# A change to a kernel

A Trainium2 kernel in raw Bass. Each change is traced through the code before it is run; then its result is given, and at the end why.

## The inputs

From the reference program:

~~~python
kernel_name = 'mk_macaron_d2_jaxref_r8_fcd4b0'
~~~

The reference program's inputs, by name, type and shape:

~~~text
L0_attn_x: float32 [16, 256, 128]
L0_attn_Wq: float32 [256, 128]
L0_attn_bq: float32 [256]
L0_attn_Wk: float32 [256, 128]
L0_attn_bk: float32 [256]
L0_attn_Wv: float32 [128, 128]
L0_attn_bv: float32 [128]
L0_attn_Wo: float32 [128, 128]
L0_attn_bo: float32 [128]
L0_attn_head_norm_w: float32 [16, 8]
L0_attn_lq1: float32 [16, 8]
L0_attn_lk1: float32 [16, 8]
L0_attn_lq2: float32 [16, 8]
L0_attn_lk2: float32 [16, 8]
L0_ffn_router_w: float32 [8, 128]
L0_ffn_experts_bias: float32 [8]
L0_ffn_w1: float32 [8, 128, 256]
L0_ffn_w3: float32 [8, 128, 256]
L0_ffn_w2: float32 [8, 256, 128]
L0_ffn_sw1: float32 [1, 128, 256]
L0_ffn_sw3: float32 [1, 128, 256]
L0_ffn_sw2: float32 [1, 256, 128]
L1_attn_q_w: float32 [128, 128]
L1_attn_k_w: float32 [128, 128]
L1_attn_v_w: float32 [128, 128]
L1_attn_o_w: float32 [128, 128]
L1_attn_cs_w1: float32 [32, 128]
L1_attn_cs_b1: float32 [32]
L1_attn_cs_w2: float32 [16, 32]
L1_attn_cs_b2: float32 [16]
L1_attn_decay_params: float32 [16, 8]
L1_ffn_ln_gamma: float32 [128]
L1_ffn_ln_beta: float32 [128]
L1_ffn_fc1_q: int32 [128, 512]
L1_ffn_fc1_scales: float32 [1, 512]
L1_ffn_fc1_bias: float32 [512]
L1_ffn_fc2_q: int32 [512, 128]
L1_ffn_fc2_scales: float32 [4, 128]
L1_ffn_fc2_bias: float32 [128]
~~~

## The kernel

This version passes the check below. Parts that the changes do not touch are left out, as marked.

~~~python
from contextlib import ExitStack
import numpy as np
import concourse.bass as bass
from concourse import mybir
F32 = mybir.dt.float32
F32R = mybir.dt.float32r
F16 = mybir.dt.float16
BF16 = mybir.dt.bfloat16
I32 = mybir.dt.int32
ALU = mybir.AluOpType
ACT = mybir.ActivationFunctionType
AX = mybir.AxisListType
P = 128
TG = 4
GN = TG * P
LN_EPS = 1e-5
REGION = 4096 + 256
# ... lines 18 to 23 stand in the diff
        self.nc, self.ctx, self.prefix = nc, ctx, prefix
        self.sems = []
# ... lines 26 to 29 left out
    def sem(self, name):
        sem = self.nc.alloc_semaphore(f"{self.prefix}_{name}")
        self.sems.append(sem)
        return sem
    def sb(self, name, shape, dt):
        return self.ctx.enter_context(self.nc.sbuf_tensor(f"{self.prefix}_{name}", shape, dt))
# ... lines 36 to 44 left out
        self.engine, self.sem, self.per_round = engine, sem, per_round
# ... lines 46 to 57 left out
class ExpertWeights:
    def __init__(self, nc, ctx, w, tiles):
        self.w = w
        D, E = w["router_T"].shape
        NE, H = E + 1, w["w1"].shape[2]
        NC = H // P
        nm = Names(nc, ctx, "exp")
# ... lines 65 to 69 left out
        self.router_lo = nm.sb("router_lo", [P, E], F16)
        self.rbias = nm.sb("rbias", [P, E], F32)
        self.ident_h = nm.sb("ident_h", [P, P], F16)
        self.earlier = nm.sb("earlier", [P, P], F16)
# ... lines 74 to 90 stand in the diff
        sp.dma_start(self.rbias[:], w["router_bias"].broadcast_to([P, E])).then_inc(self.consts_in, 16)
        sp.dma_start(self.before[:], w["earlier"]).then_inc(self.consts_in, 16)
# ... lines 93 to 98 stand in the diff
    NE = E + 1
    H = ew.up_hi.shape[3]
    NC = H // P
    NT = x.shape[1] - TG
    NG = NT // TG
    TB = 2 * TG
    BATCHES = [(0, 1), (1, 2)] + [(g, g + 2) for g in range(2, NG, 2)]
# ... lines 106 to 112 stand in the diff
        return slice(BATCHES[b][0] * TG, BATCHES[b][1] * TG)
    def size_of(b):
# ... lines 115 to 119 left out
    with ExitStack() as ctx:
        nm = Names(nc, ctx, tag)
# ... lines 122 to 124 left out
        stats = nm.sb("stats", [P, NT, 6], F32)
        mv = nm.sb("mv", [P, NT, 2], F32)
        var = nm.sb("var", [P, NT], F32)
# ... lines 128 to 134 stand in the diff
        equal = nm.sb("equal", [P, TB, E], F32)
        count = nm.sb("count", [P, TB, E], F32)
        going = nm.sb("going", [P, TB, E], F32)
        top = nm.sb("top", [P, 2, TB], F32)
        chosen = nm.sb("chosen", [P, 2, NT, E], F32)
# ... lines 140 to 153 stand in the diff
        upto = nm.sb("upto", [P, E], F32)
        all_one = nm.sb("all_one", [P, E], F32)
# ... lines 156 to 161 left out
        end_up = nm.sb("end_up", [P, 1], I32)
        pad_rows = nm.sb("pad_rows", [P, 2], I32)
        passed = nm.sb("passed", [P, SLOTS, E], F32)
        moved = nm.sb("moved", [P, SLOTS, E], F32)
# ... lines 166 to 179 stand in the diff
        o_ps = nm.ps("o_ps", [P, 2, 512], F32)
        r_ps = o_ps[:, 1, 0:NT * E].rearrange("p (t e) -> p t e", e=E)
        c_ps = o_ps[:, 1, NT * E:NT * E + 2 * (TB + 1) * E].rearrange("p (b t e) -> p b t e", b=2, e=E)
# ... lines 183 to 195 left out
        xn_hi = nm.sem("xn_hi")
        xn_lo = nm.sem("xn_lo")
# ... lines 198 to 203 left out
        scattered = nm.sem("scattered")
        gap_ready = nm.sem("gap_ready")
# ... lines 206 to 212 stand in the diff
        gT_in_psum = nm.sem("gT_in_psum")
        gT_ready = nm.sem("gT_ready")
# ... lines 215 to 218 left out
        hi_ready = nm.sem("hi_ready")
        lo_ready = nm.sem("lo_ready")
# ... lines 221 to 227 stand in the diff
        s_u = nm.sem("s_u")
        s_act = nm.sem("s_act")
# ... lines 230 to 236 left out
        def _(sp):
# ... lines 238 to 242 left out
                sp.dma_start(down[:, 0:E], w["w2"].rearrange("e (c p) d -> p e c d", p=P)).then_inc(down_in, 16)
                sp.dma_start(down[:, E], w["sw2"][0].rearrange("(c p) d -> p c d", p=P)).then_inc(down_in, 16)
# ... lines 245 to 270 stand in the diff
                pool.wait_ge(var_ready, g + 1)
                nc.gpsimd.tensor_tensor(rstd[:, g * TG:(g + 1) * TG], var[:, g * TG:(g + 1) * TG], neghalf[:, 0:TG],
                                        ALU.pow).then_inc(rstd_ready, 1)
            def scatter(g):
                batch = next(b for b in range(NB) if BATCHES[b][0] <= g < BATCHES[b][1])
                pool.wait_ge(rows_ready, batch + 1)
                pool.wait_ge(xn_lo, g + 1)
                for t in range(g * TG, (g + 1) * TG):
# ... lines 279 to 301 stand in the diff
                rstd_of(g)
            for g in range(NG):
                if g == NG - 1:
                    pads()
                scatter(g)
# ... lines 307 to 321 stand in the diff
                a.wait_ge(up_in[e], 32)
                nc.scalar.activation(ew.up_hi[:, e], up[:, e], ACT.Copy).then_inc(up_hi_done, 1)
            def normalise(g):
                a.wait_ge(shift_ready, g + 1)
                if g >= 2:
                    a.wait_ge(xn_lo, g - 1)
                for t in range(TG):
                    n = g * TG + t
                    last = nc.scalar.activation(xn[:, g % 2, t], x[:, n], ACT.Identity, bias=shift[:, n:n + 1], scale=rstd[:, n:n + 1])
# ... lines 331 to 337 stand in the diff
            def gate_tanh():
                a.wait_ge(gap_ready, NB)
# ... lines 340 to 347 left out
            def shared_high(g):
                for c in range(NC):
                    n = g * NC + c
                    a.wait_ge(s_h, n + 1)
                    if n >= HR:
                        a.wait_ge(s_done, (n - HR) // NC + 1)
                    nc.scalar.activation(h_hi[:, n % HR], h[:, c], ACT.Copy).then_inc(s_hi, 1)
# ... lines 355 to 377 left out
            for s in range(SLOTS + 3):
# ... lines 379 to 383 left out
                if s >= 3:
# ... lines 385 to 391 stand in the diff
                    if s >= HR:
                        a.wait_ge(y_in_psum, s - HR + 1)
                    nc.scalar.activation(h_hi[:, s % HR], h[:, s % 2], ACT.Copy).then_inc(hi_ready, 1)
            gate_tanh()
        @block.vector
        def _(dve):
            step = Steps(dve, dve_own, 0)
# ... lines 399 to 410 left out
            def shift_of(g):
                dve.wait_ge(rstd_ready, g + 1)
                tiles = slice(g * TG, (g + 1) * TG)
                nc.vector.scalar_tensor_tensor(shift[:, tiles], mv[:, tiles, 0], -1.0, rstd[:, tiles], ALU.mult,
                                               ALU.mult).then_inc(shift_ready, 1)
# ... lines 416 to 422 stand in the diff
                step(nc.vector.tensor_reduce(top[:, k, 0:n], values[:, 0:n], op=ALU.max, axis=AX.X))
                step(nc.vector.tensor_tensor(equal[:, 0:n], values[:, 0:n], top[:, k, 0:n].unsqueeze(2).broadcast_to([P, n, E]), ALU.is_equal))
                step(nc.vector.tensor_tensor_scan(count[:, 0:n].rearrange(flat), going[:, 0:n].rearrange(flat), equal[:, 0:n].rearrange(flat),
                                                  0.0, ALU.mult, ALU.add))
                step(nc.vector.scalar_tensor_tensor(chosen[:, k, tiles], count[:, 0:n], 1.0, equal[:, 0:n], ALU.is_equal, ALU.mult))
            def route(b):
                n, tiles = size_of(b), tiles_of(b)
                dve.wait_ge(logits_in_psum, BATCHES[b][1])
                step(nc.vector.tensor_tensor(logits[:, 0:n], r_ps[:, tiles], ew.rbias[:].unsqueeze(1).broadcast_to([P, n, E]), ALU.add))
                first_of_equals(0, logits, b)
                step(nc.vector.scalar_tensor_tensor(rest[:, 0:n], chosen[:, 0, tiles], LAST, logits[:, 0:n], ALU.mult, ALU.add))
# ... lines 434 to 439 stand in the diff
                step(nc.vector.tensor_tensor(base[:, 0:n], c_ps[:, b % 2, 0:n], run[:].unsqueeze(1).broadcast_to([P, n, E]), ALU.add))
                nc.vector.tensor_tensor(placed[:, :, 0:n], chosen[:, :, tiles], base[:, 0:n].unsqueeze(1).broadcast_to([P, 2, n, E]), ALU.mult)
                step(nc.vector.tensor_tensor(run[:], run[:], c_ps[:, b % 2, n], ALU.add))
                with nc.allow_low_precision(reason="whole numbers below 2**24"):
                    nc.vector.tensor_reduce(rows[:, :, tiles], placed[:, :, 0:n], op=ALU.add, axis=AX.X).then_inc(rows_ready, 1)
            def make_pads():
                step(nc.vector.tensor_tensor(ends[:], run[:], ew.pad_of[:, 0:E], ALU.mult))
                step(nc.vector.tensor_reduce(end[:], ends[:], op=ALU.add, axis=AX.X))
                place, spare = ew.pad_of[:, E:E + 1], ew.pad_of[:, E + 1:E + 2]
# ... lines 449 to 457 left out
            def make_tables():
# ... lines 459 to 466 left out
                step(nc.vector.tensor_tensor_scan(upto[:], all_one[:], slots_of[:], 0.0, ALU.mult, ALU.add))
                step(nc.vector.tensor_tensor(passed[:], slot_no, upto[:].unsqueeze(1).broadcast_to([P, SLOTS, E]), ALU.is_ge))
                with nc.allow_low_precision(reason="whole numbers below 2**24"):
                    nc.vector.tensor_reduce(expert_tab[:], passed[:], op=ALU.add, axis=AX.X)
# ... lines 471 to 484 stand in the diff
                step(nc.vector.tensor_scalar(gate[:, 1, 0:NT], tgap[:], -0.25, 0.25, ALU.mult, ALU.add))
            def split_low(e, n):
                dve.wait_ge(up_hi_done, n + 1)
                nc.vector.tensor_tensor(ew.up_lo[:, e], up[:, e], ew.up_hi[:, e], ALU.subtract).then_inc(up_split, 1)
            def split_down(part):
                dve.wait_ge(down_in, 32)
                step(nc.vector.tensor_copy(ew.down_hi[:, part], down[:, part]))
                nc.vector.tensor_tensor(ew.down_lo[:, part], down[:, part], ew.down_hi[:, part], ALU.subtract).then_inc(down_split, 1)
# ... lines 493 to 500 left out
            def shared_low(g):
                for c in range(NC):
                    n = g * NC + c
                    dve.wait_ge(s_hi, n + 1)
                    if n >= HR:
                        dve.wait_ge(s_done, (n - HR) // NC + 1)
                    nc.vector.tensor_tensor(h_lo[:, n % HR], h[:, c], h_hi[:, n % HR], ALU.subtract).then_inc(s_lo, 1)
            def shared_add(g):
                dve.wait_ge(s_done, g + 1)
                xs = x[:, g * TG:(g + 1) * TG].rearrange("p t d -> p (t d)")
                nc.vector.scalar_tensor_tensor(xs, o_ps[:, 0], 0.5, xs, ALU.mult, ALU.add).then_inc(s_added, 1)
            def keep_gT(s):
                dve.wait_ge(gT_in_psum, s + 1)
# ... lines 514 to 519 stand in the diff
            nc.vector.memset(either[:], 0.0)
            if first_layer:
                nc.vector.memset(ew.ones[:], 1.0)
            statistics(0)
            statistics(1)
# ... lines 525 to 532 stand in the diff
                nc.vector.tensor_tensor(ew.router_lo[:], ew.router[:], ew.router_hi[:], ALU.subtract).then_inc(router_split, 1)
# ... lines 534 to 539 left out
            for g in range(NG + 3):
# ... lines 541 to 561 left out
                if first_layer and g == 1:
# ... lines 563 to 589 stand in the diff
                nc.vector.engine_nop().then_inc(fetch_used, 1)
        @block.tensor
        def _(pe):
            def transpose_x(g):
                pe.wait_ge(xn_lo, g + 1)
                if g >= 2:
                    pe.wait_ge(xT_ready, g - 1)
# ... lines 597 to 603 stand in the diff
                if g >= 1:
# ... lines 605 to 648 left out
            def transpose_rows(s):
                pe.wait_ge(row_in[s % XR], 16 * (s // XR + 1))
                if s >= 2:
                    pe.wait_ge(gT_ready, s - 1)
                for part in range(2):
                    for j in range(J):
                        c0 = part * SLOT + j * P
# ... lines 656 to 674 left out
            def expert_down(s):
                e = experts.pop(s)
                pe.wait_ge(lo_ready, s + 1)
                if s >= 2:
                    pe.wait_ge(y_ready, s - 1)
# ... lines 680 to 688 left out
                last.then_inc(y_in_psum, 1)
            pe.wait_ge(router_split, 1) if first_layer else None
# ... lines 691 to 722 left out
            pe.wait_ge(y_ready, SLOTS)
class LaterWeights:
    def __init__(self, nc, ctx, w):
# ... lines 726 to 728 left out
        nm = Names(nc, ctx, "later")
# ... lines 730 to 741 left out
        D, QKV = w["wqkv"].shape
# ... lines 743 to 755 left out
    def load(self, sp):
        w = self.w
        sp.dma_start(self.wqkv[:], w["wqkv"]).then_inc(self.diff_in, 16)
        sp.dma_start(self.qkv_bias[:], w["qkv_bias"].broadcast_to(self.qkv_bias.shape)).then_inc(self.diff_in, 16)
        sp.dma_start(self.diff_wo[:], w["wo_T"]).then_inc(self.diff_in, 16)
        sp.dma_start(self.wo_bias[:], w["wo_bias"].broadcast_to([P, P])).then_inc(self.diff_in, 16)
# ... lines 762 to 765 left out
        sp.dma_start(self.lam_in[:], w["lam"].unsqueeze(0).broadcast_to(self.lam_in.shape)).then_inc(self.diff_in, 16)
        sp.dma_start(self.q1[:], w["fc1_q"]).then_inc(self.ffn_in, 16)
        sp.dma_start(self.s1[:], w["fc1_scales"].broadcast_to(self.s1.shape)).then_inc(self.ffn_in, 16)
        sp.dma_start(self.q2[:], w["fc2_q"].rearrange("(c p) d -> p c d", p=P)).then_inc(self.ffn_in, 16)
        sp.dma_start(self.s2[:], w["fc2_scales"].unsqueeze(0).broadcast_to(self.s2.shape)).then_inc(self.ffn_in, 16)
        sp.dma_start(self.cols[:], w["ffn1_cols"]).then_inc(self.ffn_in, 16)
        sp.dma_start(self.bias2[:], w["fc2_bias"].broadcast_to([P, P])).then_inc(self.ffn_in, 16)
# ... lines 773 to 776 left out
        sp.dma_start(self.lin_rows[:], w["rows"]).then_inc(self.lin_in, 16)
# ... lines 778 to 783 left out
    nm = Names(nc, ctx, "deq")
# ... lines 785 to 820 left out
def quantized_ffn(nc, tag, x, ident, neghalf, made, w, out_tiles=None, stored=None):
    NC = w["hi1"].shape[1] // P
    NG = x.shape[1] // TG - 1
    with ExitStack() as ctx:
        nm = Names(nc, ctx, tag)
# ... lines 826 to 840 left out
        t_ps = nm.ps("t_ps", [P, GN], F32)
# ... lines 842 to 854 left out
        y_in_psum = nm.sem("y_in_psum")
        y_ready = nm.sem("y_ready")
# ... lines 857 to 862 left out
        def _(sp):
            if out_tiles is None:
                return
            for g in range(NG):
                sp.wait_ge(z_added, g + 1)
                tiles = slice(g * TG, (g + 1) * TG)
                sp.dma_start(out_tiles[:, tiles], x[:, tiles]).then_inc(stored, 16)
            sp.wait_ge(stored, 16 * NG)
        @block.gpsimd
        def _(pool):
# ... lines 873 to 878 left out
            def add_bias(g):
                pool.wait_ge(x_kept, g + 1)
                xs = x[:, g * TG:(g + 1) * TG]
# ... lines 882 to 895 left out
        def _(a):
            def high(g):
                a.wait_ge(hT_in_psum, g + 1)
                if g >= 2:
                    a.wait_ge(y_in_psum, (g - 1) * NC)
                nc.scalar.activation(hT_hi[:, g % 2], t_ps[:], ACT.Copy).then_inc(hT_hi_ready, 1)
            def silu(g, c):
                a.wait_ge(y_in_psum, g * NC + c + 1)
                if c == 0 and g >= 2:
                    a.wait_ge(z_ready, g - 1)
                nc.scalar.activation(y[:, g % 2, c], y_ps[:, c], ACT.Silu, bias=w["bias1"][:, c:c + 1]).then_inc(y_ready, 1)
# ... lines 907 to 923 left out
        def _(dve):
# ... lines 925 to 957 left out
            def low(g):
                dve.wait_ge(hT_hi_ready, g + 1)
                nc.vector.tensor_tensor(hT_lo[:, g % 2], t_ps[:], hT_hi[:, g % 2].bitcast(F32), ALU.subtract).then_inc(hT_ready, 1)
            def add_z(g):
                dve.wait_ge(z_ready, g + 1)
                dve.wait_ge(x_biased, g + 1)
                xs = x[:, g * TG:(g + 1) * TG].rearrange("p t d -> p (t d)")
                nc.vector.scalar_tensor_tensor(xs, z_ps[:, g % 2], 0.25, xs, ALU.mult, ALU.add).then_inc(z_added, 1)
# ... lines 966 to 990 left out
        def _(pe):
# ... lines 992 to 998 left out
            def up(g, c):
                if c == 0:
                    pe.wait_ge(hT_ready, g + 1)
                if g >= 1:
                    pe.wait_ge(y_ready, (g - 1) * NC + c + 1)
# ... lines 1004 to 1006 left out
                last.then_inc(y_in_psum, 1)
            def down(g):
                pe.wait_ge(y_ready, (g + 1) * NC)
# ... lines 1010 to 1025 left out
def diff_attention(nc, tag, x, ident, neghalf, made, later, ew):
# ... lines 1027 to 1030 left out
    NB = (x.shape[1] - TG) // 2
# ... lines 1032 to 1036 left out
    QKV = 3 * MAPS * HD - MAPS * HD // 2
    W2 = QKV // 2
# ... lines 1039 to 1045 stand in the diff
        rope_cos, rope_sin = later.rope_cos, later.rope_sin
        wqkv_hi = nm.sb("wqkv_hi", [P, QKV], F32R)
# ... lines 1048 to 1050 left out
        ident_h = nm.sb("ident_h", [P, P], F16)
# ... lines 1052 to 1059 left out
        xn = nm.sb("xn", [P, 2, P], F32)
# ... lines 1061 to 1089 left out
        if ew:
            yg = nm.sb("yg", [P, 2, 2, P], F32)
        fetched = nm.sem("fetched")
        fetch_added = nm.sem("fetch_added")
# ... lines 1094 to 1134 left out
        y_in_psum = nm.sem("y_in_psum")
# ... lines 1136 to 1142 left out
        def unit(u):
# ... lines 1144 to 1148 left out
        def _(sp):
            sp.wait_ge(packs_ready, 6)
            def turn(A, B, C, D, par):
# ... lines 1152 to 1155 left out
                for half in range(2):
                    wait_apart(sp, packT_ready, A * 4 + (4 if half else 1), made)
                    if C is not None:
                        wait_apart(sp, st_ready, C * STEPS + HALF * (half + 1), made)
# ... lines 1160 to 1165 stand in the diff
        @block.gpsimd
        def _(pool):
# ... lines 1168 to 1176 left out
            nc.gpsimd.memset(v[:], 0.0).then_inc(packs_ready, 1)
            nc.gpsimd.memset(k_one[:, 0].bitcast(F32), 0.0).then_inc(packs_ready, 1)
# ... lines 1179 to 1196 stand in the diff
                        pr = prob[:, u % RING].rearrange("p (m q) -> p m q", m=n)[:, :, 0:P]
                        nc.gpsimd.affine_select(out=pr, in_=pr, compare_op=ALU.is_ge, fill=0.0, base=0,
# ... lines 1199 to 1229 left out
        def _(a):
            a.wait_ge(lam_summed, 1)
            nc.scalar.activation(lam_exp[:], lam_sum[:], ACT.Exp).then_inc(lam_exped, 1)
            def turn(A, B, C, D, par):
                for u in range(STEPS):
                    if D is not None and u == 3:
                        a.wait_ge(pv_done, (D + 1) * PAIRS)
                        a.wait_ge(o_in_psum, D * 2 + 1)
                        nc.scalar.activation(oT[:, 0], ot_ps[:, 0], ACT.Copy).then_inc(oT_copied, 1)
                    if C is not None:
# ... lines 1240 to 1243 left out
                        if u == 1:
                            a.wait_ge(qmT_in_psum, C * 2 + 2)
                            nc.scalar.activation(qmT[:, par, :, 0:P], m16[1].rearrange("p (c q) -> p c q", q=P),
                                                 ACT.Copy).then_inc(qmT_ready, 1)
                        if u == 14:
# ... lines 1249 to 1251 left out
                            nc.scalar.activation(oT[:, 0], ot_ps[:, 0], ACT.Copy).then_inc(oT_copied, 1)
                    if D is not None:
                        if u == 13:
                            a.wait_ge(onT_in_psum, D + 1)
                            nc.scalar.activation(onT[:], m_ps[:, 0, 0:S], ACT.Copy).then_inc(onT_ready, 1)
                    if A is not None:
                        if u == 3:
                            a.wait_ge(xT_in_psum, A + 1)
                            nc.scalar.activation(xT_hi[:], m_ps[:, 0, 0:S], ACT.Copy).then_inc(xT_hi_ready, 1)
                        if u == 14:
# ... lines 1262 to 1266 left out
                            for j in range(2):
                                src = rot[:, j, 0:MAPS].unsqueeze(2).broadcast_to([P, MAPS, 2, HD])
                                dst = q_pack[:, par, j].rearrange("p m (r d) -> p m r d", d=2 * HD)[:, :, :, 0:HD]
                                nc.scalar.activation(dst, src, ACT.Copy).then_inc(pack_hi, 1)
                        if u == 15:
                            if not below(A, 1):
                                a.wait_ge(packT_in_psum, A * 4)
                            for j in range(2):
                                src = rot[:, j, MAPS:].unsqueeze(2).broadcast_to([P, MAPS, 2, HD])
                                dst = k_pack[:, j, :, 0:2 * HD].rearrange("p m (r d) -> p m r d", d=HD)
                                nc.scalar.activation(dst, src, ACT.Copy).then_inc(pack_hi, 1)
                        if u == 19:
# ... lines 1279 to 1282 left out
                            nc.scalar.activation(kT[:, 0:4], m16[0].rearrange("p (c q) -> p c q", q=S),
                                                 ACT.Copy).then_inc(packT_ready, 1)
                        if u in (20, 21):
                            j = u - 20
                            a.wait_ge(packT_in_psum, A * 4 + 2 + j)
                            nc.scalar.activation(qT[:, par, :, j * P:(j + 1) * P], m16[1 - j].rearrange("p (c q) -> p c q", q=P),
                                                 ACT.Copy).then_inc(packT_ready, 1)
                    if B is not None and u == 22:
                        a.wait_ge(qmT_in_psum, B * 2 + 1)
                        nc.scalar.activation(qmT[:, 1 - par, :, P:], m16[1].rearrange("p (c q) -> p c q", q=P),
                                             ACT.Copy).then_inc(qmT_ready, 1)
                    if A is not None and u == 23:
                        a.wait_ge(packT_in_psum, A * 4 + 4)
                        nc.scalar.activation(kT[:, 4:8], m16[0].rearrange("p (c q) -> p c q", q=S),
                                             ACT.Copy).then_inc(packT_ready, 1)
            turns(a, turn)
        @block.vector
        def _(dve):
# ... lines 1301 to 1318 left out
            nc.vector.tensor_reduce(lam_sum[:], lam_in[:, 0:2], op=ALU.add, axis=AX.X).then_inc(lam_summed, 1)
# ... lines 1320 to 1326 left out
            once(nc.vector.tensor_tensor(branch[:, :, 1], lam_exp[:, 1], lam_exp[:, 0], ALU.subtract))
            nc.vector.tensor_scalar(branch[:, :, 1], branch[:, :, 1], -LAMBDA_INIT, None, ALU.add).then_inc(prepared, 1)
            nc.vector.memset(q_pack[:].bitcast(F32), 0.0).then_inc(packs_ready, 1)
# ... lines 1330 to 1341 stand in the diff
                j, m0, n = (1, 2 * u, 2) if u < 16 else (0, 4 * (u - 16), 4)
                nc.vector.tensor_reduce(q_pack[:, par, j, m0:m0 + n, 3 * HD], s_ps[:, u % 2].rearrange("p (m k) -> p m k", m=n),
                                        op=ALU.max, axis=AX.X, negate=True).then_inc(max_ready, 1)
            def weigh(b, half):
# ... lines 1346 to 1352 left out
                nc.vector.tensor_tensor(weighted[:, :, 16 * half:16 * half + 16], om[:, :, :, 0:HD],
                                        inv[:].unsqueeze(3).broadcast_to([P, 2, 16, HD]), ALU.mult).then_inc(o_weighted, 1)
# ... lines 1355 to 1363 left out
            def turn(A, B, C, D, par):
                for u in range(STEPS):
# ... lines 1366 to 1374 left out
                    if ew and A is not None:
                        if u in (9, 14) and 1 <= A < NB - 1:
                            add_fetched(A, (u - 9) // 5)
                        if u == 20 and 1 <= A < NB - 1:
                            dve.wait_ge(fetch_added, A * 4)
                    if A is not None:
# ... lines 1381 to 1388 left out
                        if u == 3:
                            dve.wait_ge(xT_hi_ready, A + 1)
                            nc.vector.tensor_tensor(xT_lo[:], m_ps[:, 0, 0:S], xT_hi[:].bitcast(F32),
                                                    ALU.subtract).then_inc(xT_ready, 1)
# ... lines 1393 to 1422 left out
                    if D is not None:
# ... lines 1424 to 1432 left out
                        if u == 15:
                            dve.wait_ge(y_in_psum, D + 1)
                            xs = x[:, bass.ds(D * 2, 2)]
# ... lines 1436 to 1445 left out
            dve.wait_ge(x_added, 2 * NB)
# ... lines 1447 to 1612 left out
def linear_attention(nc, tag, x, ident, neghalf, made, later):
# ... lines 1614 to 1622 left out
    with ExitStack() as ctx:
        nm = Names(nc, ctx, tag)
        w_in, c_in, wo, cs2, b1, rows = later.lin_w, later.lin_c, later.lin_wo, later.lin_cs2, later.lin_b1, later.lin_rows
# ... lines 1626 to 1638 left out
        xn = nm.sb("xn", [P, TG, P], F32)
# ... lines 1640 to 1678 left out
        y_ready = nm.sem("y_ready")
# ... lines 1680 to 1682 left out
        def pairs(engine, group):
# ... lines 1684 to 1775 left out
        def _(dve):
# ... lines 1777 to 1792 left out
            def low(g, b):
                dve.wait_ge(xT_hi_ready, g + 1)
                nc.vector.tensor_tensor(xT_lo[:, b], tkq_ps[:], xT_hi[:, b].bitcast(F32), ALU.subtract).then_inc(xT_ready, 1)
# ... lines 1796 to 1811 left out
            nc.vector.tensor_scalar(half_b2[:], rows[:, 0:1], 0.5, None, ALU.mult).then_inc(prepared, 1)
# ... lines 1813 to 1820 left out
            def scan(g, b, f):
# ... lines 1822 to 1829 left out
                if not early(g, 1) or f >= STATES:
                    dve.wait_ge(y_ready, n + 1 - STATES)
                nc.vector.tensor_tensor_scan(state[:, f % STATES], lam_ps[:, b], kv[:, f % RING],
                                             0.0, ALU.mult, ALU.add).then_inc(state_ready, 1)
            def add_out(g, b):
                dve.wait_ge(y_used, (g + 1) * NF)
                xs = x[:, bass.ds(g * TG, TG)].rearrange("p t d -> p (t d)")
                nc.vector.tensor_tensor(xs, xs, o_ps[:, b], ALU.add).then_inc(x_added, 1)
# ... lines 1838 to 1859 left out
        def _(pe):
# ... lines 1861 to 1887 left out
            def output(g, b, f):
                pe.wait_ge(y_ready, g * NF + f + 1)
# ... lines 1890 to 1920 left out
def build(nc, phases, x_d, const, ins, out_d):
    T = x_d.shape[0] * x_d.shape[1] // P
    with ExitStack() as ctx:
        nm = Names(nc, ctx, "all")
# ... lines 1925 to 1934 left out
        with nc.Block() as block:
            @block.sync
            def _(sp):
                sp.dma_start(ident[:], const["ident"]).then_inc(experts.consts_in, 16)
                for q in range(4):
                    tiles = slice(q * T // 4, (q + 1) * T // 4)
                    sp.dma_start(x[:, tiles], x_tiles[:, tiles]).then_inc(x_in[q], 16)
                    if q == 0:
                        experts.load_consts(sp)
                if "a" not in phases:
                    sp.wait_ge(experts.consts_in, experts.CONSTS)
# ... lines 1946 to 1949 left out
            def _(dve):
                nc.vector.memset(neghalf[:], -0.5)
                nc.vector.memset(x[:, T:], 0.0).then_inc(made, 1)
# ... lines 1953 to 1967 left out
        else:
            with nc.Block() as block:
                @block.sync
                def _(sp):
                    sp.dma_start(out_tiles, x[:, 0:T]).then_inc(stored, 16)
                    sp.wait_ge(stored, 16)
_NAMES = ['L0_attn_x', 'L0_attn_Wq', 'L0_attn_bq', 'L0_attn_Wk', 'L0_attn_bk', 'L0_attn_Wv', 'L0_attn_bv', 'L0_attn_Wo', 'L0_attn_bo', 'L0_attn_head_norm_w', 'L0_attn_lq1', 'L0_attn_lk1', 'L0_attn_lq2', 'L0_attn_lk2', 'L0_ffn_router_w', 'L0_ffn_experts_bias', 'L0_ffn_w1', 'L0_ffn_w3', 'L0_ffn_w2', 'L0_ffn_sw1', 'L0_ffn_sw3', 'L0_ffn_sw2', 'L1_attn_q_w', 'L1_attn_k_w', 'L1_attn_v_w', 'L1_attn_o_w', 'L1_attn_cs_w1', 'L1_attn_cs_b1', 'L1_attn_cs_w2', 'L1_attn_cs_b2', 'L1_attn_decay_params', 'L1_ffn_ln_gamma', 'L1_ffn_ln_beta', 'L1_ffn_fc1_q', 'L1_ffn_fc1_scales', 'L1_ffn_fc1_bias', 'L1_ffn_fc2_q', 'L1_ffn_fc2_scales', 'L1_ffn_fc2_bias']
def layout(inputs):
# ... lines 1976 to 1979 left out
    d["router_T"] = a["L0_ffn_router_w"].T
    d["router_bias"] = a["L0_ffn_experts_bias"].reshape(1, -1)
    d["earlier"] = np.triu(np.ones((P, P), np.float32), 1)
    E = d["router_T"].shape[1]
# ... lines 1984 to 1991 stand in the diff
    d["wo_bias"] = a["L0_attn_bo"].reshape(1, -1)
    d["head_w"] = a["L0_attn_head_norm_w"].reshape(-1, 1)
    d["lam"] = np.stack([a["L0_attn_lq1"], a["L0_attn_lq2"], a["L0_attn_lk1"], a["L0_attn_lk2"]])
# ... lines 1995 to 2030 left out
~~~

## The check

Each version is built for the chip and then run in the instruction-level simulator with its race detector on. The run must end, and the outputs must be finite and agree with the reference within bounds. A version can fail by a data race, a semaphore race, a deadlock, NaN or inf, wrong values, a read of memory that it has not written, or a refusal by the build. The simulator fills memory that was never written with NaN and refuses most reads of bytes that still belong to an earlier tile. The race detector takes semaphore waits and drains, with what follows from them, as order. Queue order serves between TensorE's matmuls and transposes, except in the row-tile case below; on another engine it does not order a compute instruction's write after an earlier compute instruction's read, whatever the distance. It also counts as data races, when nothing orders them, two engines on one PSUM bank and 32-partition quadrant, reads included; two matmuls from different row tiles of one tiling mode into one bank and quadrant; and two Pool instructions in which different Q7 cores both read or both write the same 16 partitions, the cores being counted from each operand's start partition. A wait on an engine's compute instruction covers its earlier compute instructions. Most reads of SBUF or PSUM bytes last written under another tensor's name are refused, padding included.

## Change 1, to the kernel above

~~~diff
--- before.py
+++ after.py
@@ -18,6 +18,8 @@
 PAD = 16
 SLOT = 256
 SLOTS = 39
+ROW = 2 * P + 4
+NO_TOKEN = 1 << 20
 LAMBDA_INIT = 0.8 - 0.6
 class Names:
     def __init__(self, nc, ctx, prefix):
@@ -74,17 +76,20 @@
         self.ones = nm.sb("ones", [P, P], F16)
         self.region = nm.sb("region", [P, E], F32)
         self.slot_row = nm.sb("slot_row", [P, SLOTS], F32)
-        self.pad_of = nm.sb("pad_of", [P, E + 2], F32)
-        self.zeros = nm.sb("zeros", [P, PAD * 2 * P], F16)
-        self.y_rows = nm.sb("y_rows", [P, 2, tiles], I32)
+        self.pad_of = nm.sb("pad_of", [P, E + 3], F32)
+        self.zeros = nm.sb("zeros", [P, PAD * ROW], F16)
+        self.pair_row = nm.sb("pair_row", [P, tiles], F32)
+        self.own_row = nm.sb("own_row", [P, SLOTS, SLOT // P], F32)
         self.gate = nm.sb("gate", [P, 2, tiles], F32)
         self.router = nm.sb("router", [P, E], F32)
         self.before = nm.sb("before", [P, P], F32)
         self.consts_in = nm.sem("consts_in")
         rows = E * REGION + P * PAD + P
-        self.xs = nc.dram_tensor("exp_xs", [rows, 2 * P], F16, kind="Internal").ap()
-        self.ys = nc.dram_tensor("exp_ys", [SLOTS * SLOT, P], F32, kind="Internal").ap()
-    CONSTS = 7 * 16
+        pairs = 2 * P * tiles
+        self.xs = nc.dram_tensor("exp_xs", [rows, ROW], F16, kind="Internal").ap()
+        self.ys = nc.dram_tensor("exp_ys", [pairs + SLOTS * SLOT, P], F32, kind="Internal").ap()
+        self.results = self.ys[0:pairs].rearrange("(n p i) d -> p n i d", p=P, i=2)
+    CONSTS = 9 * 16
     def load_consts(self, sp):
         w, E = self.w, self.region.shape[1]
         sp.dma_start(self.router[:], w["router_T"]).then_inc(self.consts_in, 16)
@@ -93,6 +98,8 @@
         sp.dma_start(self.region[:], w["region"].broadcast_to([P, E])).then_inc(self.consts_in, 16)
         sp.dma_start(self.slot_row[:], w["slot_row"].broadcast_to([P, SLOTS])).then_inc(self.consts_in, 16)
         sp.dma_start(self.pad_of[:], w["pad_of"]).then_inc(self.consts_in, 16)
+        sp.dma_start(self.pair_row[:], w["pair_row"]).then_inc(self.consts_in, 16)
+        sp.dma_start(self.own_row[:], w["own_row"]).then_inc(self.consts_in, 16)
 def sorted_moe(nc, tag, x, ident, neghalf, made, ew, first_layer, fetched_here, x_in=None, later=None):
     w = ew.w
     E = ew.router_hi.shape[1]
@@ -106,7 +113,7 @@
     NB = len(BATCHES)
     J = SLOT // P
     XR, HR, YR = 8, 4, 4
-    HELD = 6
+    YG = 2 if first_layer else 4
     AHEAD = 4
     LAST = -3.0e38
     def tiles_of(b):
@@ -128,7 +135,8 @@
         rstd = nm.sb("rstd", [P, NT], F32)
         shift = nm.sb("shift", [P, NT], F32)
         xn = nm.sb("xn", [P, 2, TG, P], F32)
-        xh = nm.sb("xh", [P, NT, 2, P], F16)
+        xh = nm.sb("xh", [P, NT, ROW], F16)
+        xh_words = xh[:, :, 2 * P:].bitcast(F32)
         xT = nm.sb("xT", [P, NG, 2, GN], F16)
         logits = nm.sb("logits", [P, TB, E], F32)
         rest = nm.sb("rest", [P, TB, E], F32)
@@ -140,14 +148,11 @@
         either = nm.sb("either", [P, NB, TB + 1, E], F16)
         base = nm.sb("base", [P, TB, E], F32)
         placed = nm.sb("placed", [P, 2, TB, E], F32)
-        later_by = nm.sb("later_by", [P, E], F32)
-        shifted = nm.sb("shifted", [P, 2, NT, E], F32)
-        shift_by = nm.sb("shift_by", [P, 2, NT], F32)
         run = nm.sb("run", [P, E], F32)
         rows = nm.sb("rows", [P, 2, NT], I32)
         gap = nm.sb("gap", [P, NT], F32)
         tgap = nm.sb("tgap", [P, NT], F32)
-        y_rows, gate = ew.y_rows, ew.gate
+        gate = ew.gate
         n_of = nm.sb("n_of", [P, E], F32)
         filled = nm.sb("filled", [P, E, NT * P // SLOT], F32)
         slots_of = nm.sb("slots_of", [P, E], F32)
@@ -166,14 +171,17 @@
         slot_at = nm.sb("slot_at", [P, SLOTS], F32)
         row_tab = nm.sb("row_tab", [P, SLOTS], I32)
         expert_tab = nm.sb("expert_tab", [P, SLOTS], I32)
-        xg = nm.sb("xg", [P, XR, J, 2 * P], F16)
+        own_region = nm.sb("own_region", [P, SLOTS], F32)
+        place = nm.sb("place", [P, 2, J], F32)
+        dest = nm.sb("dest", [P, SLOTS, J], I32)
+        xg = nm.sb("xg", [P, XR, J, ROW], F16)
         xgT = nm.sb("xgT", [P, 2, 2, SLOT], F16)
         act = nm.sb("act", [P, 2, 512], F32)
         h = nm.sb("h", [P, 2, 512], F32)
         h_hi = nm.sb("h_hi", [P, HR, 512], F16)
         h_lo = nm.sb("h_lo", [P, HR, 512], F16)
         y_sb = nm.sb("y_sb", [P, YR, J, P], F32)
-        yg = nm.sb("yg", [P, 2, TG, 2, P], F32)
+        yg = nm.sb("yg", [P, YG, TG, 2, P], F32)
         t_ps = nm.ps("t_ps", [P, 2, 2 * GN], F16)
         g_ps = nm.ps("g_ps", [P, 2, 512], F32)
         u_ps = nm.ps("u_ps", [P, 2, 512], F32)
@@ -206,7 +214,7 @@
         tgap_ready = nm.sem("tgap_ready")
         tables_ready = nm.sem("tables_ready")
         pads_ready = nm.sem("pads_ready")
-        y_rows_ready = nm.sem("y_rows_ready")
+        dest_ready = nm.sem("dest_ready")
         zeroed = nm.sem("zeroed")
         spare_in = nm.sem("spare_in")
         row_in = [nm.sem(f"row_in{i}") for i in range(XR)]
@@ -221,7 +229,7 @@
         y_in_psum = nm.sem("y_in_psum")
         y_ready = nm.sem("y_ready")
         y_stored = [nm.sem(f"y_stored{i}") for i in range(YR)]
-        fetched = [nm.sem(f"fetched{i}") for i in range(2)]
+        fetched = [nm.sem(f"fetched{i}") for i in range(YG)]
         x_added = nm.sem("x_added")
         fetch_used = nm.sem("fetch_used")
         s_g = nm.sem("s_g")
@@ -245,26 +253,27 @@
             if later:
                 later.load(sp)
             if first_layer:
-                sp.wait_ge(zeroed, 1)
+                sp.wait_ge(zeroed, 2)
                 spare = ew.xs[E * REGION:E * REGION + P * PAD]
                 sp.dma_start(spare.rearrange("(p r) d -> p (r d)", p=P), ew.zeros[:]).then_inc(spare_in, 16)
             def fetch_rows(s):
                 row = sp.value_load(row_tab[0:1, s:s + 1], min_val=0, max_val=E * REGION + P * PAD - SLOT)
                 if s >= XR:
                     sp.wait_ge(gT_in_psum, s - XR + 1)
+                    sp.wait_ge(dest_ready, s - XR + 1)
                 sp.dma_start(xg[:, s % XR], ew.xs[bass.ds(row, SLOT)].rearrange("(j p) d -> p j d", p=P)).then_inc(row_in[s % XR], 16)
-            def store_rows(s):
-                sp.wait_ge(y_ready, s + 1)
-                sp.dma_start(ew.ys[s * SLOT:(s + 1) * SLOT].rearrange("(j p) d -> p j d", p=P), y_sb[:, s % YR]).then_inc(y_stored[s % YR], 16)
             sp.wait_ge(scattered, (2 * NT + 2) * 16)
             if first_layer:
                 sp.wait_ge(spare_in, 16)
             sp.wait_ge(tables_ready, 1)
-            for s in range(SLOTS + HELD):
-                if s < SLOTS:
-                    fetch_rows(s)
-                if s >= HELD:
-                    store_rows(s - HELD)
+            for s in range(SLOTS):
+                fetch_rows(s)
+            for i in range(YR):
+                sp.wait_ge(y_stored[i], 16 * J * len(range(i, SLOTS, YR)))
+            for k in range(fetched_here):
+                if k >= YG:
+                    sp.wait_ge(fetch_used, k - YG + 1)
+                sp.dma_start(yg[:, k % YG], ew.results[:, k * TG:(k + 1) * TG]).then_inc(fetched[k % YG], 16)
         @block.gpsimd
         def _(pool):
             def rstd_of(g):
@@ -279,23 +288,21 @@
                     for k in range(2):
                         nc.gpsimd.indirect_dma_start(
                             out=ew.xs, out_offset=bass.IndirectOffsetOnAxis(ap=rows[:, k, t:t + 1], axis=0),
-                            in_=xh[:, t].rearrange("p a d -> p (a d)"), in_offset=None).then_inc(scattered, 16)
+                            in_=xh[:, t], in_offset=None).then_inc(scattered, 16)
             def pads():
                 pool.wait_ge(pads_ready, 1)
                 for k, unit in enumerate((PAD, 1)):
                     nc.gpsimd.indirect_dma_start(
                         out=ew.xs.rearrange("(n r) d -> n (r d)", r=unit),
                         out_offset=bass.IndirectOffsetOnAxis(ap=pad_rows[:, k:k + 1], axis=0),
-                        in_=ew.zeros[:, 0:unit * 2 * P], in_offset=None).then_inc(scattered, 16)
-            def fetch(k):
-                if k >= 2:
-                    pool.wait_ge(fetch_used, k - 1)
-                for t in range(TG):
-                    for i in range(2):
-                        nc.gpsimd.indirect_dma_start(
-                            out=yg[:, k % 2, t, i], out_offset=None, in_=ew.ys,
-                            in_offset=bass.IndirectOffsetOnAxis(ap=y_rows[:, i, k * TG + t:k * TG + t + 1], axis=0),
-                        ).then_inc(fetched[k % 2], 16)
+                        in_=ew.zeros[:, 0:unit * ROW], in_offset=None).then_inc(scattered, 16)
+            def send(s):
+                pool.wait_ge(dest_ready, s + 1)
+                pool.wait_ge(y_ready, s + 1)
+                for j in range(J):
+                    nc.gpsimd.indirect_dma_start(
+                        out=ew.ys, out_offset=bass.IndirectOffsetOnAxis(ap=dest[:, s, j:j + 1], axis=0),
+                        in_=y_sb[:, s % YR, j], in_offset=None).then_inc(y_stored[s % YR], 16)
             if first_layer:
                 nc.gpsimd.memset(ew.zeros[:].bitcast(F32), 0.0).then_inc(zeroed, 1)
             for g in range(AHEAD):
@@ -307,15 +314,7 @@
                 for n in ahead_at(g):
                     rstd_of(n)
             for s in range(SLOTS):
-                pool.wait_ge(hi_ready, s + 1)
-                if s >= HR:
-                    pool.wait_ge(y_in_psum, s - HR + 1)
-                nc.gpsimd.tensor_tensor(h_lo[:, s % HR], h[:, s % 2], h_hi[:, s % HR], ALU.subtract).then_inc(lo_ready, 1)
-            for i in range(YR):
-                pool.wait_ge(y_stored[i], 16 * len(range(i, SLOTS, YR)))
-            pool.wait_ge(y_rows_ready, 1)
-            for k in range(fetched_here):
-                fetch(k)
+                send(s)
         @block.scalar
         def _(a):
             def split_high(e):
@@ -331,7 +330,7 @@
                 last.then_inc(xn_ready, 1)
             def high(g):
                 a.wait_ge(xn_ready, g + 1)
-                nc.scalar.activation(xh[:, g * TG:(g + 1) * TG, 0], xn[:, g % 2], ACT.Copy).then_inc(xn_hi, 1)
+                nc.scalar.activation(xh[:, g * TG:(g + 1) * TG, 0:P], xn[:, g % 2], ACT.Copy).then_inc(xn_hi, 1)
             def keep_xT(g):
                 a.wait_ge(xT_in_psum, g + 1)
                 nc.scalar.activation(xT[:, g].rearrange("p a n -> p (a n)"), t_ps[:, g % 2], ACT.Copy).then_inc(xT_ready, 1)
@@ -385,7 +384,7 @@
                     n = s - 3
                     a.wait_ge(y_in_psum, n + 1)
                     if n >= YR:
-                        a.wait_ge(y_stored[n % YR], 16 * (n // YR))
+                        a.wait_ge(y_stored[n % YR], 16 * J * (n // YR))
                     nc.scalar.activation(y_sb[:, n % YR].rearrange("p j d -> p (j d)"), o_ps[:, n % 2, 0:J * P], ACT.Copy).then_inc(y_ready, 1)
                 if s < SLOTS:
                     a.wait_ge(h_ready, s + 1)
@@ -416,7 +415,7 @@
             def low(g):
                 dve.wait_ge(xn_hi, g + 1)
                 tiles = slice(g * TG, (g + 1) * TG)
-                nc.vector.tensor_tensor(xh[:, tiles, 1], xn[:, g % 2], xh[:, tiles, 0], ALU.subtract).then_inc(xn_lo, 1)
+                nc.vector.tensor_tensor(xh[:, tiles, P:2 * P], xn[:, g % 2], xh[:, tiles, 0:P], ALU.subtract).then_inc(xn_lo, 1)
             def first_of_equals(k, values, b):
                 n, tiles = size_of(b), tiles_of(b)
                 flat = "p t e -> p (t e)"
@@ -434,6 +433,8 @@
                 first_of_equals(1, rest, b)
                 nc.vector.tensor_tensor(either[:, b, 0:n], chosen[:, 0, tiles], chosen[:, 1, tiles], ALU.add).then_inc(either_ready, 1)
                 nc.vector.tensor_tensor(gap[:, tiles], top[:, 0, 0:n], top[:, 1, 0:n], ALU.subtract).then_inc(gap_ready, 1)
+                step(nc.vector.tensor_tensor(rest[:, 0:n], chosen[:, 0, tiles], ew.region[:].unsqueeze(1).broadcast_to([P, n, E]), ALU.mult))
+                nc.vector.tensor_reduce(xh_words[:, tiles, 0], rest[:, 0:n], op=ALU.add, axis=AX.X)
             def place_rows(b):
                 n, tiles = size_of(b), tiles_of(b)
                 dve.wait_ge(ranks_in_psum, b + 1)
@@ -471,14 +472,8 @@
                 step(nc.vector.tensor_tensor(moved[:], passed[:], jump[:].unsqueeze(1).broadcast_to([P, SLOTS, E]), ALU.mult))
                 step(nc.vector.tensor_reduce(slot_at[:], moved[:], op=ALU.add, axis=AX.X))
                 step(nc.vector.tensor_tensor(slot_at[:], slot_at[:], ew.slot_row[:], ALU.add))
+                step(nc.vector.tensor_scalar(own_region[:], expert_tab[:], float(REGION), None, ALU.mult))
                 nc.vector.tensor_copy(row_tab[:], slot_at[:]).then_inc(tables_ready, 1)
-            def make_y_rows():
-                step(nc.vector.tensor_tensor(later_by[:], upto[:], slots_of[:], ALU.subtract))
-                step(nc.vector.tensor_tensor(later_by[:], later_by[:], ew.region[:], ALU.subtract))
-                step(nc.vector.tensor_tensor(shifted[:].rearrange("p k t e -> p (k t) e"), chosen[:].rearrange("p k t e -> p (k t) e"),
-                                             later_by[:].unsqueeze(1).broadcast_to([P, 2 * NT, E]), ALU.mult))
-                step(nc.vector.tensor_reduce(shift_by[:], shifted[:], op=ALU.add, axis=AX.X))
-                nc.vector.tensor_tensor(y_rows[:, :, 0:NT], rows[:], shift_by[:], ALU.add).then_inc(y_rows_ready, 1)
             def gates():
                 dve.wait_ge(tgap_ready, 1)
                 nc.vector.tensor_scalar(gate[:, 0, 0:NT], tgap[:], 0.25, 0.25, ALU.mult, ALU.add)
@@ -514,6 +509,16 @@
                 if s >= 2:
                     dve.wait_ge(u_ready, s - 1)
                 nc.vector.tensor_copy(xgT[:, s % 2].rearrange("p a n -> p (a n)"), t_ps[:, s % 2, 0:2 * SLOT]).then_inc(gT_ready, 1)
+            def address(s):
+                words = xg[:, s % XR, :, 2 * P:].bitcast(F32)
+                step(nc.vector.scalar_tensor_tensor(place[:, s % 2], words[:, :, 0], own_region[:, s:s + 1], words[:, :, 1],
+                                                    ALU.not_equal, ALU.add))
+                nc.vector.tensor_tensor(dest[:, s], place[:, s % 2], ew.own_row[:, s], ALU.min).then_inc(dest_ready, 1)
+            def slot_low(s):
+                dve.wait_ge(hi_ready, s + 1)
+                if s >= HR:
+                    dve.wait_ge(y_in_psum, s - HR + 1)
+                nc.vector.tensor_tensor(h_lo[:, s % HR], h[:, s % 2], h_hi[:, s % HR], ALU.subtract).then_inc(lo_ready, 1)
             nc.vector.memset(going[:, :, 1:], 1.0)
             nc.vector.memset(going[:, :, 0], 0.0)
             nc.vector.memset(all_one[:], 1.0)
@@ -525,8 +530,13 @@
             if first_layer:
                 dve.wait_ge(ew.consts_in, ew.CONSTS)
             nc.vector.tensor_copy(run[:], ew.region[:])
+            nc.vector.tensor_copy(xh_words[:, :, 1], ew.pair_row[:])
             shift_of(0)
             if first_layer:
+                dve.wait_ge(zeroed, 1)
+                pad_words = ew.zeros[:].bitcast(F32).rearrange("p (r w) -> p r w", w=ROW // 2)
+                nc.vector.memset(pad_words[:, :, P:P + 1], -1.0)
+                nc.vector.tensor_copy(pad_words[:, :, P + 1], ew.pad_of[:, E + 2:E + 3].broadcast_to([P, PAD])).then_inc(zeroed, 1)
                 nc.vector.tensor_copy(ew.earlier[:], ew.before[:])
                 nc.vector.tensor_copy(ew.ident_h[:], ident[:])
                 step(nc.vector.tensor_copy(ew.router_hi[:], ew.router[:]))
@@ -563,27 +573,29 @@
                     split_down(slice(E, NE))
                 if first_layer and g == NG:
                     split_down(slice(0, E))
-            make_y_rows()
             keep_gT(0)
+            address(0)
             for s in range(SLOTS):
                 if s + 1 < SLOTS:
                     keep_gT(s + 1)
+                    address(s + 1)
+                if s >= 1:
+                    slot_low(s - 1)
                 dve.wait_ge(act_ready, s + 1)
                 dve.wait_ge(u_ready, s + 1)
-                if s >= 2:
-                    dve.wait_ge(lo_ready, s - 1)
                 nc.vector.tensor_tensor(h[:, s % 2], act[:, s % 2], u_ps[:, s % 2], ALU.mult).then_inc(h_ready, 1)
+            slot_low(SLOTS - 1)
             gates()
             n_added = 0
             dve.wait_ge(s_added, NG)
             for k in range(fetched_here):
-                dve.wait_ge(fetched[k % 2], 16 * 2 * TG * (k // 2 + 1))
+                dve.wait_ge(fetched[k % YG], 16 * (k // YG + 1))
                 for i in range(2):
                     if i:
                         dve.wait_ge(x_added, n_added)
                     for t in range(TG):
                         n = k * TG + t
-                        last = nc.vector.scalar_tensor_tensor(x[:, n], yg[:, k % 2, t, i], gate[:, i, n:n + 1], x[:, n], ALU.mult, ALU.add)
+                        last = nc.vector.scalar_tensor_tensor(x[:, n], yg[:, k % YG, t, i], gate[:, i, n:n + 1], x[:, n], ALU.mult, ALU.add)
                         last.then_inc(x_added, 1)
                         n_added += 1
                 dve.wait_ge(x_added, n_added)
@@ -597,7 +609,7 @@
                 for part in range(2):
                     for t in range(TG):
                         c0 = part * GN + t * P
-                        last = nc.tensor.transpose(t_ps[:, g % 2, c0:c0 + P], xh[:, g * TG + t, part], ew.ident_h[:])
+                        last = nc.tensor.transpose(t_ps[:, g % 2, c0:c0 + P], xh[:, g * TG + t, part * P:(part + 1) * P], ew.ident_h[:])
                 last.then_inc(xT_in_psum, 1)
             def router_product(g):
                 pe.wait_ge(xT_ready, g + 1)
@@ -1039,7 +1051,6 @@
     SCALE = HD ** -0.5
     PACK = 32
     RMS_EPS = 1e-6
-    FETCH_AT = (17, 19, 21, 23)
     with ExitStack() as ctx:
         nm = Names(nc, ctx, tag)
         qkv_bias, wo_bias, head_w, lam_in = later.qkv_bias, later.wo_bias, later.head_w, later.lam_in
@@ -1160,6 +1171,10 @@
                     for r in range(4):
                         rows, ch = slice(32 * r, 32 * r + 32), slice(4 * half, 4 * half + 4)
                         sp.dma_start(k_one[rows, par, r, ch], kT[rows, ch]).then_inc(k_one_ready[half], 16)
+                if ew and A + 2 < NB:
+                    if A >= 1:
+                        sp.wait_ge(fetch_added, A * 4)
+                    sp.dma_start(yg[:], ew.results[:, 2 * A + 4:2 * A + 6]).then_inc(fetched, 16)
             turns(sp, turn)
             for half in range(2):
                 sp.wait_ge(k_one_ready[half], NB * 64)
@@ -1179,18 +1194,8 @@
             pool.wait_ge(packs_ready, 4)
             nc.gpsimd.memset(v[:, :, :, :, HD:HD + 1].rearrange("p a b c d -> p (a b c) d"), 1.0).then_inc(packs_ready, 1)
             nc.gpsimd.memset(k_pack[:, :, :, 3 * HD:3 * HD + 1].rearrange("p a b c -> p (a b) c"), 1.0).then_inc(packs_ready, 1)
-            def fetch(A, n):
-                if n == 0 and A >= 1:
-                    pool.wait_ge(fetch_added, A * 4)
-                i, t = divmod(n, 2)
-                tile = 2 * A + 4 + t
-                nc.gpsimd.indirect_dma_start(
-                    out=yg[:, i, t], out_offset=None, in_=ew.ys,
-                    in_offset=bass.IndirectOffsetOnAxis(ap=ew.y_rows[:, i, tile:tile + 1], axis=0)).then_inc(fetched, 16)
             def turn(A, B, C, D, par):
                 for u in range(STEPS):
-                    if ew and A is not None and A + 2 < NB and u in FETCH_AT:
-                        fetch(A, FETCH_AT.index(u))
                     if C is not None:
                         key, m0, n = unit(u)
                         wait_apart(pool, exp_ready, C * STEPS + u + 1, made)
@@ -1330,12 +1335,12 @@
             nc.vector.memset(k_pack[:].bitcast(F32), 0.0).then_inc(packs_ready, 1)
             def add_fetched(A, i):
                 if i == 0:
-                    dve.wait_ge(fetched, A * 64)
+                    dve.wait_ge(fetched, A * 16)
                 else:
                     dve.wait_ge(fetch_added, A * 4 - 2)
                 for t in range(2):
                     n = A * 2 + 2 + t
-                    nc.vector.scalar_tensor_tensor(x[:, n], yg[:, i, t], ew.gate[:, i, n:n + 1], x[:, n],
+                    nc.vector.scalar_tensor_tensor(x[:, n], yg[:, t, i], ew.gate[:, i, n:n + 1], x[:, n],
                                                    ALU.mult, ALU.add).then_inc(fetch_added, 1)
             def maxima(B, u, par):
                 dve.wait_ge(s_ready, B * STEPS + u + 1)
@@ -1984,8 +1989,11 @@
     d["region"] = (np.arange(E, dtype=np.float32) * REGION).reshape(1, -1)
     d["slot_row"] = (np.arange(SLOTS, dtype=np.float32) * SLOT).reshape(1, -1)
     p = np.arange(P)
+    T = d["x"].shape[0] * d["x"].shape[1]
     d["pad_of"] = np.concatenate([p[:, None] // PAD == np.arange(E), p[:, None] % PAD,
-                                  E * REGION + P * PAD + p[:, None]], axis=1).astype(np.float32)
+                                  E * REGION + P * PAD + p[:, None], np.full((P, 1), NO_TOKEN)], axis=1).astype(np.float32)
+    d["pair_row"] = (2 * np.arange(T, dtype=np.float32)).reshape(-1, P).T
+    d["own_row"] = (2 * T + np.arange(SLOTS * SLOT, dtype=np.float32)).reshape(SLOTS, -1, P).transpose(2, 0, 1)
     d["wqkv"] = np.concatenate([a["L0_attn_Wq"], a["L0_attn_Wk"], a["L0_attn_Wv"]], axis=0).T
     d["qkv_bias"] = np.concatenate([a["L0_attn_bq"], a["L0_attn_bk"], a["L0_attn_bv"]]).reshape(1, -1)
     d["wo_T"] = a["L0_attn_Wo"].T
~~~

### Trace

1. Hunks in order.
- Constants: `ROW = 260` halves, `NO_TOKEN = 1<<20`.
- ExpertWeights: `pad_of` gains a column, `zeros` becomes 16 x 260, `pair_row` and `own_row` replace `y_rows`, `xs` rows widen, `ys` becomes `pairs` + 9984 rows with a `results` view, and `CONSTS` becomes 9*16.
- `YG` replaces `HELD`; `xh` rows carry two F32 words; the shift buffers go; `own_region`, `place`, `dest` appear; `xg` widens; `yg` is `YG` deep; `dest_ready` is new.
- SP: waits `zeroed` 2, drops the stores, waits `y_stored`, loads `yg` plainly.
- Pool: scatters whole rows, `send` replaces `fetch`, the `h_lo` work leaves.
- ACT: slices, and `16 * J` counts.
- DVE: words in `route`, `own_region`, `address`, `slot_low`, padding words, loop order.
- PE: a slice of `xh`.
- diff_attention: the fetch moves from Pool to SP, `yg` is indexed `[t, i]`.
- `layout`: new constants.

2. Constants count. `ident` plus router, rbias, before, region, slot_row and pad_of make the old 7; pair_row and own_row make 9. `pad_of` has E + 1 + 1 + 1 columns, matching `[P, E + 3]`. The wait `ew.CONSTS` precedes the copies from `pair_row` and `pad_of`.

3. Row arithmetic. `pair_row[p, n] = 2*(128n + p)`, and `results` uses "(n p i)", so row 2*(128n+p)+i. These agree. `own_row[p, s, j] = 2T + 256s + 128j + p`, the last being 2T + 9983, inside `pairs + SLOTS * SLOT` when `pairs = 2*P*tiles` equals 2T. The construction with `tiles` is left out; 39 slots and a region of 4096 + 256 rows suit T = 4096 and 32 tiles, and the pair_row DMA needs the same equality.

4. Address formula. `place` = (word0 != own_region) + word1. For a token whose first choice is expert e, word0 = e*4352 = own_region in e's slot, giving i = 0; in its second expert's slot i = 1. Padding has word0 = -1 and word1 = 1048576, so `ALU.min` picks `own_row`. A spare slot has `expert_tab` = E and reads only padding rows, so it also lands on `own_row`. All values are exact in fp32. Every (token, i) pair is written once, and no index repeats in one DMA.

5. Padding bytes. Does anything read `zeros` before its words are set? Pool's memset raises `zeroed` to 1; DVE waits for 1, writes word 128 and word 129 of each 130-word row, and the second instruction raises it to 2. SP waits 2. Pool's `pads()` waits `pads_ready`, which DVE raises later in its own stream, so that wait covers both writes. `zeros[:, 0:unit * ROW]` is one or sixteen full rows, matching the destination view.

6. Token words in `xh`. Word 1 is copied before any routing. Word 0 comes from `tensor_reduce(xh_words[:, tiles, 0], ...)` with no increment. `scatter` waits `rows_ready` for the batch, raised by DVE in `place_rows` after that reduce, so it is covered. The halves written by ACT and DVE are different bytes. Rows are 520 bytes, so the F32 view starts at byte 512 of each row, 4-byte aligned.

7. Reuse of `rest` in `route`. The new product overwrites `rest` after `first_of_equals(1, rest, b)`, whose steps waited past its reads. The unstepped reduce then reads `rest`; the next batch's write to it follows several steps, which cover it. `expert_tab` is written unstepped, but `step(... moved ...)` lies between it and the `own_region` read. The body of Steps is left out; its use in `first_of_equals` depends on it waiting for the instruction it wraps.

8. `address(s)` reads `xg`, filled by DMA. The preceding `keep_gT(s)` waits `gT_in_psum`, raised by TensorE after `row_in`, so the data has landed. Refill for s = 8 waits both `gT_in_psum` 1 and `dest_ready` 1. `place[:, 0]` at s = 2 is rewritten after the step of s = 1, which covers the min of s = 0. `dest` is never reused.

9. The removed `dve.wait_ge(lo_ready, s - 1)` protected `h[:, s % 2]`. The check does not take DVE's queue order as ordering a compute instruction's write after an earlier one's read, so queue order alone is not enough. At s = 2, `slot_low(0)` was issued in trip 1; trip 2 runs `address(3)`, whose step is waited for and covers it. At s = 38 there is no `address`: `slot_low(37)` waits `hi_ready` 38, which follows `h_ready` 38 from h(37), issued after `slot_low(36)`. This closes the last trip too. ACT's reads of the same buffer are covered by the `hi_ready` waits.

10. `h_lo` ring: `slot_low(4)` waits `y_in_psum` 1. The first four follow `u_ready`, raised from TensorE work after the shared products.

11. Could the move deadlock? `lo_ready` s+1 is now raised in trip s+1, after `keep_gT(s + 2)`, so TensorE must transpose slot s+2 before the down product of s. ACT takes y of s-3 in trip s, consistent with a lagging down product; the TensorE loop is left out. Even a lag of one, with the transpose one ahead, puts transpose s+2 first.

12. `send(s)`: two DMAs add 32 to `y_stored[s % 4]`. ACT for n = 4 waits 16*2*1 before overwriting, so no two users share the count. Send order on Pool needs `dest_ready` and `y_ready` only, and neither waits on later Pool work. SP's final wait is 32*10 for i = 0 to 2 and 32*9 for i = 3, totalling 39 slots. The skill on DMA says only the full increment means landed; these are full counts.

13. Final fetch: `fetched[k % YG]` reaches 16*(k//YG+1); refill waits `fetch_used` k-YG+1. Shapes are [128, 4, 2, 128] on both sides.

14. diff_attention: the load in turn A covers tiles 2A+4 and 2A+5; turn A+1 adds tiles 2A+4 onward after `fetched` (A+1)*16. The next load waits `fetch_added` A*4, raised at u = 9 and 14, while SP has already waited for work of u = 23. A being None here depends on a guard left out, but the printed `A * 4` just above needs the same guard.

15. Space: the first layer loses `shifted` (2048 bytes) and others against small gains, so it shrinks. The later layer gains 8192 bytes for `yg`, offset by about 2 KB; its total cannot be formed.

16. Forecast: no fault is found. The riskiest new access is the write of `h[:, s % 2]` after DVE's own read in `slot_low`, closed by the step in `address(s + 1)` and by `dve.wait_ge(hi_ready, s + 1)` at the end. Residual doubt lies in space and the unseen TensorE order.

Verdict before the run: it passes the check (chance of passing: 80 in 100).

### Result

The version passed the check. It also gave the right result on a Trainium2 chip.

## Why change 1 passed

A near version produced NaN or inf:

~~~text
NonfiniteError: exp_zeros has 48 nonfinite elements, 0.009014423076923078%
~~~

From that version to this one (the hunks that bear on the fault; 4 others are left out):

~~~diff
--- before.py
+++ after.py
@@ -20,4 +20,5 @@
 SLOTS = 39
 ROW = 2 * P + 4
+NO_TOKEN = 1 << 20
 LAMBDA_INIT = 0.8 - 0.6
 class Names:
@@ -508,6 +512,7 @@
             def address(s):
                 words = xg[:, s % XR, :, 2 * P:].bitcast(F32)
-                nc.vector.scalar_tensor_tensor(dest[:, s], words[:, :, 0], own_region[:, s:s + 1], words[:, :, 1],
-                                               ALU.not_equal, ALU.add).then_inc(dest_ready, 1)
+                step(nc.vector.scalar_tensor_tensor(place[:, s % 2], words[:, :, 0], own_region[:, s:s + 1], words[:, :, 1],
+                                                    ALU.not_equal, ALU.add))
+                nc.vector.tensor_tensor(dest[:, s], place[:, s % 2], ew.own_row[:, s], ALU.min).then_inc(dest_ready, 1)
             def slot_low(s):
                 dve.wait_ge(hi_ready, s + 1)
@@ -1987,6 +1992,7 @@
     T = d["x"].shape[0] * d["x"].shape[1]
     d["pad_of"] = np.concatenate([p[:, None] // PAD == np.arange(E), p[:, None] % PAD,
-                                  E * REGION + P * PAD + p[:, None], 2 * T - 1 + p[:, None]], axis=1).astype(np.float32)
+                                  E * REGION + P * PAD + p[:, None], np.full((P, 1), NO_TOKEN)], axis=1).astype(np.float32)
     d["pair_row"] = (2 * np.arange(T, dtype=np.float32)).reshape(-1, P).T
+    d["own_row"] = (2 * T + np.arange(SLOTS * SLOT, dtype=np.float32)).reshape(SLOTS, -1, P).transpose(2, 0, 1)
     d["wqkv"] = np.concatenate([a["L0_attn_Wq"], a["L0_attn_Wk"], a["L0_attn_Wv"]], axis=0).T
     d["qkv_bias"] = np.concatenate([a["L0_attn_bq"], a["L0_attn_bk"], a["L0_attn_bv"]]).reshape(1, -1)
~~~

The easiest place to break is the second padding word. `pad_words[:, :, P + 1]` is written as F32, but the DMAs read the bytes through `ew.zeros` with no bitcast, so as F16, and the halves must be finite for the check. The line that keeps this right is `np.full((P, 1), NO_TOKEN)`: 1 << 20 is 0x49800000, with halves 0x4980 and 0x0000. The other word, -1.0, is 0xBF800000, also with finite halves.

The near version stored `2 * T - 1 + p[:, None]`. With T = 4096, 8192 + q is 0x46000000 + q * 1024, so the low half has exponent 31 and mantissa 0, an infinity, when q is 31, 63 or 95. Three partitions times 16 rows gives 48, the count in the message. Its percentage implies 532480 elements, which is 128 * 4160, all of `zeros`.

A constant word no longer names a destination, so `address` takes `ALU.min` with `own_row`. Token words are safe too: `pair_row` is even and at most 8190, so bits 10 and 11 of the low half stay 0; region words, e * 4352, have a zero low half.

The finite test follows the dtype of the view that is read: `ew.zeros[:]` and `ew.zeros[:, 0:unit * ROW]` are F16 views, since neither takes a bitcast.

The trace in hindsight. The forecast was right. Steps 4 and 5 were the deciding ones: the constant padding word, the `min` and the order of the writes. No step tested the words as F16 halves, which is what the near run broke on; step 16 named `h[:, s % 2]` as riskiest instead.

Step 15 is loose: "offset by about 2 KB". Removed buffers total 2592 bytes and added ones 1440, so the net offset is 1152 bytes.

Steps 2, 4, 8, 9, 12, 13 and 14 recount correctly. Step 3's T = 4096 follows from the printed shape of `L0_attn_x`, 16 * 256, and agrees with the 48. Step 7 rested on the unseen Steps body, steps 10 and 11 on the unseen TensorE loop, and step 14 on an unseen guard. The pass settles the doubts over space and slot order for this version.

To carry over. When F32 words are stored through a bitcast in an F16 tensor and an instruction or a DMA reads them without one, write out the 16-bit halves of every value and check that none has exponent bits all ones, since the finite check goes by the dtype of the view through which an operand is read.
